# A change to a kernel

A Trainium2 kernel in raw Bass. Each change is traced through the code before it is run; then its result is given, and at the end why.

## The inputs

From the reference program:

~~~python
kernel_name = 'mk_vit_tower_postln_d1_tok_img768_r4_ba472e'
~~~

The reference program's inputs, by name, type and shape:

~~~text
x: float32 [16, 3, 112, 112]
L0_tok_W: float32 [192, 768]
L0_tok_b: float32 [192]
L0_attn_Wq: float32 [192, 192]
L0_attn_Wk: float32 [192, 192]
L0_attn_Wv: float32 [192, 192]
L0_attn_Wu: float32 [192, 192]
L0_attn_Wg: float32 [36, 192]
L0_attn_Wo: float32 [192, 192]
L0_attn_prior_mu: float32 [1, 1, 12, 16]
L0_attn_prior_log_tau: float32 [1, 1, 12, 1]
L0_ffn_gate_weight: float32 [16, 192]
L0_ffn_Wg: float32 [16, 768, 192]
L0_ffn_Wu: float32 [16, 768, 192]
L0_ffn_Wd: float32 [16, 192, 768]
L0_ffn_Ws_g: float32 [384, 192]
L0_ffn_Ws_u: float32 [384, 192]
L0_ffn_Ws_d: float32 [192, 384]
~~~

## The kernel

This version passes the check below. Parts that the changes do not touch are left out, as marked.

~~~python
from contextlib import ExitStack
import concourse.bass as bass
from concourse import mybir
ALU = mybir.AluOpType
ACT = mybir.ActivationFunctionType
AX_X = mybir.AxisListType.X
F32 = mybir.dt.float32
I32 = mybir.dt.int32
U32 = mybir.dt.uint32
F32R = mybir.dt.float32r
IMAGES, PATCH, SIDE = 16, 16, 7
L = SIDE * SIDE
TOKENS = IMAGES * L
PIX = 3 * PATCH * PATCH
D = 192
H, DH = 12, 16
TT = 2 * L
NT = TOKENS // TT
KX = PIX // 128
KP = KX // 2
DK = D // 2
KA, KB = 128, D - 128
E = 16
CAP = -(-TOKENS * 2 // E)
F = 4 * D
FK = F // 128
FS = F // 2
FSK = FS // 128
HALF = TOKENS // 2
QUART = HALF // 2
ROUNDS = -(-CAP // 8)
YT = 112
NY = TOKENS // YT
NY_DVE = 4
FH = FK // 2
WG, WB, WD, WE = 0, 2 * F, 3 * F, 3 * F + FK * D
EPS = 1e-5
Y_BANKS = (0, 1, 2, 5, 7, 3, 4)
RING = 4
WRING = 5
SBUFS = 3
SMALL = 4
HP = 32
HG, HR = 3, 4
NH = NT // 2
SEQ = (0, 2, 1, 3, 4, 6, 5, 7)
WARM = 2
QKT_BANKS = {1: 4, 2: 6}
C_ID, C_TRI, C_REV = 0, 128, 128 + TT
C_SLO = C_REV + CAP
C_SHI = C_SLO + 128
C_COS = C_SHI + 128
C_SIN = C_COS + DH
C_T = C_SIN + DH
C_RT = C_T + 1
C_NRT = C_RT + 1
C_EPS = C_NRT + 1
C_RTB = C_EPS + 1
C_N = C_RTB + NH * H
P_BA, P_BB, P_TAU, P_N = 0, 1, 2, 2 + H
QK, VU = 2 * D, 2 * D + 2 * H
def build(nc, x, w_patch, w_proj, w_o, params, mu, consts, token_no, w_gate, w_exp, ws_gu, ws_d, out):
    h1_dram = nc.dram_tensor("h1_rows", (TOKENS, D + KB), F32, kind="Internal").ap()
    y_dram = nc.dram_tensor("y_rows", (TOKENS, D), F32, kind="Internal").ap()
    with ExitStack() as ctx:
        def sb(name, shape, dt=F32):
            return ctx.enter_context(nc.sbuf_tensor(name, shape, dt))
        def sem(name):
            return ctx.enter_context(nc.semaphore(name))
        banks = [ctx.enter_context(nc.psum_tensor(f"banks{2 * i}{2 * i + 1}", [128, 2, 512], F32)) for i in range(4)]
        bank = [banks[i // 2][:, i % 2, :] for i in range(8)]
# ... lines 72 to 75 left out
        w_sb = sb("w_sb", [128, WRING, WE])
# ... lines 77 to 80 left out
        def sa(name, shape, dt=F32):
            return attention.enter_context(nc.sbuf_tensor(name, shape, dt))
# ... lines 83 to 109 left out
        def sproj(name, shape, dt=F32):
            return projections.enter_context(nc.sbuf_tensor(name, shape, dt))
# ... lines 112 to 114 left out
        wproj_sb = sproj("wproj_sb", [128, 2, QK + VU])
        projections.close()
        v3 = sa("v3", [TT, 2, (H + 1) * 3 * DH])
        pT = sa("pT", [TT, 2, HR, HG * TT])
# ... lines 119 to 126 left out
        mv1 = sa("mv1", [TT, SMALL, 5])
        attention.close()
        token_sb = sb("token_sb", [CAP, TOKENS])
        hsT = sb("hsT", [128, FSK, TOKENS])
# ... lines 131 to 133 left out
        top_idx = sb("top_idx", [48, 8 * ROUNDS], U32)
        top_row = sb("top_row", [48, CAP])
        top_T = sb("top_T", [CAP, 2, 48])
        pick = sb("pick", [CAP, 5, E])
        place = sb("place", [CAP, TOKENS])
        place_r = sb("place_r", [CAP, TOKENS], F32R)
        o_hi = sb("o_hi", [CAP, D], F32R)
        o_lo = sb("o_lo", [CAP, D], F32R)
        row_i = sb("row_i", [CAP, E], I32)
        score = sb("score", [CAP, E])
        xg = sb("xg", [CAP, RING, D + KB])
        xT = sb("xT", [KA, 2, 2 * CAP])
        silu_g = sb("silu_g", [128, 2, FH * CAP])
        hidT = sb("hidT", [128, 2, FH * CAP])
        hid_hi = sb("hid_hi", [128, 2, 2, FH * CAP], F32R)
        hid_lo = sb("hid_lo", [128, 2, 2, FH * CAP], F32R)
        wd_hi = sb("wd_hi", [128, 2, FK * D], F32R)
        wd_lo = sb("wd_lo", [128, 2, FK * D], F32R)
        o_exp = sb("o_exp", [CAP, 2, D])
        y_base = sb("y_base", [TT, 2, NT, D])
        y = sb("y", [YT, NY, D])
        bn2 = sb("bn2", [YT, NY, 6])
        mv2 = sb("mv2", [YT, NY, 2])
        std2 = sb("std2", [YT, 4, NY])
        y_n = sb("y_n", [YT, NY, D])
        consts_in, par_in, rest_in, wo_in, ws_in, mu_in_row = (sem(n) for n in (
            "consts_in", "par_in", "rest_in", "wo_in", "ws_in", "mu_in_row"))
        proj_in = [sem(f"proj_in{c}") for c in range(2)]
        wp_in = [sem(f"wp_in{c}") for c in range(KP)]
        x_in = [[sem(f"x_in{h}{c}") for c in range(KP)] for h in range(2)]
        h1_out = sem("h1_out")
        warm_ready, emb_a_done, emb_b_done, h0A_ready, h0B_ready, wv_ready = (sem(n) for n in (
            "warm_ready", "emb_a_done", "emb_b_done", "h0A_ready", "h0B_ready", "wv_ready"))
        tau_clip, tau_exp, tau_ready, qk_zero, es_zero = (sem(n) for n in (
            "tau_clip", "tau_exp", "tau_ready", "qk_zero", "es_zero"))
        qk_psum, vug_psum, qk_read, qk_ready, vug_ready, sq_ready, n2_ready, usum_done, u_read, s_ready, s_all = (
            sem(n) for n in ("qk_psum", "vug_psum", "qk_read", "qk_ready", "vug_ready", "sq_ready", "n2_ready",
                             "usum_done", "u_read", "s_ready", "s_all"))
        sT_psum, sT_sub, sT_exp, es_psum, es_ready, cum_done, cum_read = (sem(n) for n in (
            "sT_psum", "sT_sub", "sT_exp", "es_psum", "es_ready", "cum_done", "cum_read"))
        n2_clip, norm_sqrt, norm_ready, gate_ready, vcoef_ready, parts_ready, coef_ready = (sem(n) for n in (
            "n2_clip", "norm_sqrt", "norm_ready", "gate_ready", "vcoef_ready", "parts_ready", "coef_ready"))
        qkT_psum, qkT_ready, score_done, p_ready, v3_zero, v3_ready, att_psum, mix_ready = (sem(n) for n in (
            "qkT_psum", "qkT_ready", "score_done", "p_ready", "v3_zero", "v3_ready", "att_psum", "mix_ready"))
        att_ready, osq_ready, ovar_ready, ostd_ready, on_ready, oT_psum, oT_ready, wo_done = (sem(n) for n in (
            "att_ready", "osq_ready", "ovar_ready", "ostd_ready", "on_ready", "oT_psum", "oT_ready", "wo_done"))
        r1_var, r1_std, r1_ready, h1_ready, h1T_psum, h1T_ready = (sem(n) for n in (
            "r1_var", "r1_std", "r1_ready", "h1_ready", "h1T_psum", "h1T_ready"))
        top_max, top_left, up_s_ready = sem("top_max"), sem("top_left"), sem("up_s_ready")
        w_in = [sem(f"w_in{n}") for n in range(WRING)]
        xg_in = [sem(f"xg_in{n}") for n in range(RING)]
        logit_psum, logit_ready, shared_gu, silu_s_ready, hs_ready, top_ready, top_psum, topT_ready, rev_psum = (
            sem(n) for n in ("logit_psum", "logit_ready", "shared_gu", "silu_s_ready", "hs_ready", "top_ready",
                             "top_psum", "topT_ready", "rev_psum"))
        pick_ready, row_ready, score_ready, shared_y, base_ready, base_added, base_out, y_add, y_in = (
            sem(n) for n in ("pick_ready", "row_ready", "score_ready", "shared_y", "base_ready", "base_added",
                             "base_out", "y_add", "y_in"))
        x_psum, xT_ready, gu_done, silu_ready, h_ready, down_done, out_ready = (sem(n) for n in (
            "x_psum", "xT_ready", "gu_done", "silu_ready", "h_ready", "down_done", "out_ready"))
        o_hi_ready, o_lo_ready = sem("o_hi_ready"), sem("o_lo_ready")
        wd_hi_ready, wd_lo_ready, hid_hi_ready, hid_lo_ready = (sem(n) for n in (
            "wd_hi_ready", "wd_lo_ready", "hid_hi_ready", "hid_lo_ready"))
        tokens_in, hs_last, place_ready, last_psum, y_sum = (sem(n) for n in (
            "tokens_in", "hs_last", "place_ready", "last_psum", "y_sum"))
        y_var, y_std, y_rstd, y_norm, y_norm_act, y_out = (sem(n) for n in (
            "y_var", "y_std", "y_rstd", "y_norm", "y_norm_act", "y_out"))
        v_order, p_order, p_parts = sem("v_order"), sem("p_order"), sem("p_parts")
        ident = cst[:, C_ID:C_ID + 128]
        tri = cst[0:TT, C_TRI:C_TRI + TT]
        tri_mu = cst[0:TT + 1, C_TRI:C_TRI + TT]
        rev = cst[0:CAP, C_REV:C_REV + CAP]
        eps = cst[0:TT, C_EPS:C_EPS + 1]
        rt, nrt = cst[0:TT, C_RT:C_RT + 1], cst[0:TT, C_NRT:C_NRT + 1]
        def heads(ap, n=H):
            return ap.rearrange("p (h e) -> p h e", h=n)
        def by_tile(ap):
            return ap.rearrange("p (j h) -> p j h", j=NH)
        def tiles(g):
            return slice(g * NH, (g + 1) * NH)
        def cols(g):
            return slice(g * NH * H, (g + 1) * NH * H)
        def pair_tiles(p):
            return slice(SEQ[2 * p], SEQ[2 * p + 1] + 1, 2)
        def of_tile(j):
            return slice(j * TT, (j + 1) * TT)
        def r_bank(j):
            return bank[6 + j % 2]
        def m_bank(g):
            return bank[(2, 7)[g]]
        block = ctx.enter_context(nc.Block())
        @block.sync
        def _(sp):
            for c in range(KP):
                sp.dma_start(wp_sb[:, 2 * c:2 * c + 2, :], w_patch[:, 2 * c:2 * c + 2, :]).then_inc(wp_in[c], 16)
                sp.dma_start(x_sb[:, 0, 2 * c:2 * c + 2, :], x[0, c]).then_inc(x_in[0][c], 16)
            for part in (1, 0):
                sp.dma_start(wproj_sb[:, part, :], w_proj[part]).then_inc(proj_in[part], 16)
            sp.dma_start(cst[:, :], consts).then_inc(consts_in, 16)
            for c in range(KP):
                sp.dma_start(x_sb[:, 1, 2 * c:2 * c + 2, :], x[1, c]).then_inc(x_in[1][c], 16)
# ... lines 234 to 239 left out
            sp.dma_start(wsd_sb[:, :, :], ws_d).then_inc(ws_in, 16)
            for e in range(WRING):
                sp.dma_start(w_sb[:, e, :], w_exp[e]).then_inc(w_in[e], 16)
            for j in range(NT):
                sp.wait_ge(h1_ready, j + 1)
                sp.dma_start(h1_dram[j * TT:(j + 1) * TT, 0:D], h1[:, j, :]).then_inc(h1_out, 16)
                sp.dma_start(h1_dram[j * TT:(j + 1) * TT, D:D + KB], h1[:, j, KA:D]).then_inc(h1_out, 16)
            sp.dma_start(token_sb[:, :], token_no).then_inc(tokens_in, 16)
            sp.wait_ge(base_added, 1)
            sp.dma_start(y_dram.rearrange("(j p) d -> p j d", j=NT), y_base[:, 1, :, :]).then_inc(base_out, 16)
            for e in range(WRING, E):
                sp.wait_ge(down_done, e - WRING + 1)
                sp.dma_start(w_sb[:, e % WRING, :], w_exp[e]).then_inc(w_in[e % WRING], 16)
            sp.wait_ge(y_add, 16 * (E - 2))
            sp.dma_start(y[:, :, :], y_dram.rearrange("(p t) d -> p t d", t=NY)).then_inc(y_in, 16)
            out_rows = out.rearrange("(p t) d -> p t d", t=NY)
            for part, done in ((slice(0, NY_DVE), y_norm), (slice(NY_DVE, NY), y_norm_act)):
                sp.wait_ge(done, part.stop - part.start)
                sp.dma_start(out_rows[:, part, :], y_n[:, part, :]).then_inc(y_out, 16)
            sp.wait_ge(y_out, 32)
        @block.tensor
        def _(pe):
# ... lines 262 to 264 left out
            def keep_busy(n, b=2):
                for _ in range(n):
                    pe.matmul(bank[b][0:TT, 0:HALF], cst[:, 0:TT], cst[:, 0:HALF], start=True, stop=True)
# ... lines 268 to 278 left out
            def embed_b(h, c):
                if h and c == 0:
                    pe.wait_ge(h0B_ready, h)
                pe.wait_ge(x_in[h][c], 16)
                for k in (2 * c, 2 * c + 1):
                    for q in range(2):
                        last = pe.matmul(bank[1][q * KB:(q + 1) * KB, 0:QUART], wp_sb[:, k, KA:D],
                                         x_sb[:, h, k, q * QUART:(q + 1) * QUART], start=(k == 0), stop=(k == KX - 1))
                        if k == KX - 1:
                            last.then_inc(emb_b_done, 1)
# ... lines 289 to 304 left out
            def project(n):
# ... lines 306 to 308 left out
                for b, w0, cs in parts:
# ... lines 310 to 313 left out
                    pe.matmul(bank[4 + 2 * q + b][0:TT, 0:cs], h0TA[:, of_tile(j)], wproj_sb[:, 0, w0:w0 + cs],
                              start=False, stop=True).then_inc((qk_psum, vug_psum)[b], 1)
            def sum_u(p):
                pe.wait_ge(vug_ready, 2 * p + 2)
                if p == 0:
                    pe.wait_ge(mu_in_row, 16)
                else:
                    pe.wait_ge(u_read, p)
                for q in range(2):
                    last = pe.matmul(bank[3 if p < 3 else 7][0:TT, q * D:(q + 1) * D], tri_mu,
                                     vug[:, SEQ[2 * p + q], D:2 * D], start=True, stop=True)
                last.then_inc(usum_done, 1)
            def turn_s(g):
                pe.wait_ge(s_all, g + 1)
                if g:
                    pe.wait_ge(qkT_ready, 3)
                pe.transpose(m_bank(g)[0:NT * H, 0:TT], es_s[:, 1, :], ident[0:TT, 0:TT]).then_inc(sT_psum, 1)
            def turn_es(g):
                pe.wait_ge(sT_exp, g + 1)
                pe.transpose(m_bank(g)[0:TT, 128:128 + NT * H], sT[:, 2, :], ident[0:NT * H, 0:NT * H])\
                    .then_inc(es_psum, 1)
            def sum_es(g):
                pe.wait_ge(es_ready, g + 1)
                pe.matmul(m_bank(g)[0:TT, 256:256 + 2 * NH * H].rearrange("p (a b) -> p a b", a=2), tri,
                          es_s[:, :, cols(g)], start=True, stop=True).then_inc(cum_done, 1)
            def turn_qk(i):
                if i == 0:
# ... lines 341 to 400 left out
            def project_o(j):
# ... lines 402 to 415 left out
                pe.matmul(r_bank(j)[0:TT, D - 128:D], h0TB[:, j // NH, c0:c0 + TT],
                          cst[:, (C_SLO, C_SHI)[q]:(C_SLO, C_SHI)[q] + 128], start=False, stop=True).then_inc(wo_done, 1)
            def turn_h1(j):
                pe.wait_ge(h1_ready, j + 1)
                pe.wait_ge(p_ready, 2 * min(j + 5, NT))
                if j >= 1:
                    pe.wait_ge(h1T_ready, j)
                for c in range(2):
                    last = pe.transpose(bank[3][0:DK, c * TT:(c + 1) * TT], h1[:, j, c * DK:(c + 1) * DK],
                                        ident[0:TT, 0:TT])
                last.then_inc(h1T_psum, 1)
            def logits(j):
                pe.wait_ge(h1T_ready, j + 1)
                pe.wait_ge(h1_ready, min(j + 2, NT))
                for c in range(2):
                    last = pe.matmul(r_bank(j + 1)[0:64, D:D + TT], wgate_sb[:, c, :], h1T[:, c, of_tile(j)],
                                     start=(c == 0), stop=(c == 1))
                last.then_inc(logit_psum, 1)
            def shared_part(m, part):
                n, f = divmod(m, FSK)
                f0 = part * FS + f * 128
                for c in range(2):
                    last = pe.matmul(bank[4 * part + m % 2][:, 0:HALF], wsgu_sb[:, c, f0:f0 + 128],
                                     h1T[:, c, n * HALF:(n + 1) * HALF], start=(c == 0), stop=(c == 1))
                if part:
                    last.then_inc(shared_gu, 1)
            def shared(m):
                if m >= 2:
                    pe.wait_ge(up_s_ready, m - 1)
                shared_part(m, 0)
                shared_part(m, 1)
            def shared_down(j):
                pe.wait_ge(hs_ready, FSK if j < NT // 2 else 2 * FSK - 1)
                if j >= NT // 2:
                    pe.wait_ge(hs_last, 1)
# ... lines 451 to 552 left out
            pe.transpose(bank[3][0:CAP, 0:48], top_val[:, 0:CAP], ident[0:48, 0:48])
            pe.transpose(bank[3][0:CAP, 48:96], top_row[:, :], ident[0:48, 0:48]).then_inc(top_psum, 1)
            pe.wait_ge(topT_ready, 1)
            pe.matmul(bank[2][0:CAP, 0:2 * E], rev, top_T[:, :, 32:48], start=True, stop=True).then_inc(rev_psum, 1)
            for j in range(NT // 2, NT):
                shared_down(j)
            keep_busy(1, 0)
            def turn_x(e):
                pe.wait_ge(xg_in[e % RING], 16 * (e // RING + 1))
                if e >= 1:
                    pe.wait_ge(xT_ready, e)
                for c in range(2):
                    last = pe.transpose(bank[4][0:KA, c * CAP:(c + 1) * CAP], xg[:, e % RING, c * KA:(c + 1) * KA],
                                        ident[0:CAP, 0:CAP])
                last.then_inc(x_psum, 1)
            def gate_up_low(e):
                for h in range(2):
                    if e >= 1:
                        pe.wait_ge(h_ready, 2 * (e - 1) + h + 1)
                    for i in range(FH):
                        f0 = (h * FH + i) * 128
                        for part, rows in ((0, slice(0, KB)), (1, slice(KB, 2 * KB))):
                            pe.matmul(bank[2 * h + part][:, i * CAP:(i + 1) * CAP],
                                      w_sb[rows, e % WRING, WB + f0:WB + f0 + 128], xT[rows, e % 2, CAP:2 * CAP],
                                      start=(i == 0), stop=False)
            def gate_up(e, h):
                for i in range(FH):
                    f0 = (h * FH + i) * 128
                    for part in range(2):
                        last = pe.matmul(bank[2 * h + part][:, i * CAP:(i + 1) * CAP],
                                         w_sb[:, e % WRING, WG + part * F + f0:WG + part * F + f0 + 128],
                                         xT[:, e % 2, 0:CAP], start=False, stop=(i == FH - 1))
                last.then_inc(gu_done, 1)
            def down(e):
                pe.wait_ge(wd_lo_ready, e + 1)
                pe.wait_ge(hid_lo_ready, 2 * e + 2)
                if e >= 2:
                    pe.wait_ge(out_ready, e - 1)
                k = e % 2
                for m, (hid, w) in enumerate(((hid_hi, wd_hi), (hid_lo, wd_hi), (hid_hi, wd_lo))):
                    for f in range(FK):
                        last = pe.matmul(bank[5 + k][0:CAP, 0:D], hid[:, k, f // FH, f % FH * CAP:(f % FH + 1) * CAP],
                                         w[:, k, f * D:(f + 1) * D], start=(m == 0 and f == 0),
                                         stop=(m == 2 and f == FK - 1))
                last.then_inc(down_done, 1)
            turn_x(0)
            pe.wait_ge(row_ready, 1)
            for e in range(E):
                pe.wait_ge(w_in[e % WRING], 16 * (e // WRING + 1))
                pe.wait_ge(xT_ready, e + 1)
                gate_up_low(e)
                gate_up(e, 0)
                gate_up(e, 1)
                if e + 1 < E:
                    turn_x(e + 1)
                if e >= 1:
                    down(e - 1)
            down(E - 1)
            pe.wait_ge(place_ready, 2)
            pe.wait_ge(base_ready, NT)
            pe.wait_ge(o_hi_ready, 1)
            for t in range(NY):
                pe.matmul(bank[Y_BANKS[t]][0:YT, 0:D], place_r[:, t * YT:(t + 1) * YT], o_hi[:, :],
                          start=True, stop=False)
            pe.wait_ge(o_lo_ready, 1)
            for t in range(NY):
                pe.matmul(bank[Y_BANKS[t]][0:YT, 0:D], place_r[:, t * YT:(t + 1) * YT], o_lo[:, :],
                          start=False, stop=False)
            pe.wait_ge(out_ready, E)
            for t in range(NY):
                pe.matmul(bank[Y_BANKS[t]][0:YT, 0:D], place[:, t * YT:(t + 1) * YT], o_exp[:, (E - 1) % 2, :],
                          start=False, stop=True).then_inc(last_psum, 1)
        @block.scalar
        def _(act):
            act.dma_start(par[:, :], params).then_inc(par_in, 16)
            act.dma_start(mu_in[:, :], mu).then_inc(par_in, 16)
            def embedded_a(h):
                act.wait_ge(emb_a_done, h + 1)
                if h == 0:
                    act.wait_ge(par_in, 32)
                act.activation(h0TA[:, h * HALF:(h + 1) * HALF], bank[0][:, 0:HALF], ACT.Identity,
                               bias=par[:, P_BA:P_BA + 1]).then_inc(h0A_ready, 1)
            def copy_vug(n):
                act.wait_ge(vug_psum, n + 1)
                act.copy(vug[0:TT, SEQ[n], :], bank[5 + 2 * (n % 2)][0:TT, 0:VU]).then_inc(vug_ready, 1)
            def square(n):
                act.wait_ge(qk_ready, n + 1)
                if n >= 4:
                    act.wait_ge(n2_ready, n // 2 - 1)
                act.activation(heads(squares[:, n // 2 % 2, n % 2, :], 2 * H),
                               heads(qk[:, SEQ[n], :], 2 * H)[:, :, 0:DH], ACT.Square).then_inc(sq_ready, 1)
            def root_norm(g):
                act.wait_ge(n2_clip, g + 1)
                act.activation(rnorm[:, tiles(g), :], norm2[:, tiles(g), :], ACT.Sqrt).then_inc(norm_sqrt, 1)
            def tanh_gates(g):
                act.wait_ge(vug_ready, NH * (g + 1))
                act.activation(gates[:, tiles(g), :], vug[0:TT, tiles(g), 2 * D:VU], ACT.Tanh, scale=0.5)\
                    .then_inc(gate_ready, 1)
            def exp_s(g):
                act.wait_ge(sT_sub, g + 1)
                act.activation(sT[:, 2, :], sT[:, 1, :], ACT.Exp).then_inc(sT_exp, 1)
            def copy_qkT(i):
                act.wait_ge(qkT_psum, i + 1)
                if i >= 2:
                    act.wait_ge(score_done, HR * (i - 1))
                act.copy(qkT[:, i % 2, :, :], banks[QKT_BANKS.get(i, 0) // 2][:, :, 0:HG * TT]).then_inc(qkT_ready, 1)
            def square_o(j):
                act.wait_ge(att_ready, j + 1)
                if j >= 2:
                    act.wait_ge(ovar_ready, j - 1)
                act.activation(o_sq[:, j % 2, :], o_att[:, j % SMALL, :], ACT.Square).then_inc(osq_ready, 1)
            def root_o(j):
                act.wait_ge(ovar_ready, j + 1)
                act.activation(o_var[:, j % SMALL, H:2 * H], o_var[:, j % SMALL, 0:H], ACT.Sqrt, bias=eps,
                               scale=1.0 / DH).then_inc(ostd_ready, 1)
            def copy_oT(j):
                act.wait_ge(oT_psum, j + 1)
                if j >= 2:
                    act.wait_ge(wo_done, j - 1)
                act.copy(oT[:, j % 2, :], bank[2 if j else 6][0:DK, 0:2 * TT]).then_inc(oT_ready, 1)
            def root_r(j):
                act.wait_ge(r1_var, j + 1)
                act.activation(mv1[:, j % SMALL, 2:3], mv1[:, j % SMALL, 1:2], ACT.Sqrt, bias=eps).then_inc(r1_std, 1)
            def normalise_r(j):
                act.wait_ge(r1_ready, j + 1)
                act.activation(h1[:, j, :], r_bank(j)[0:TT, 0:D], ACT.Identity, bias=mv1[:, j % SMALL, 4:5],
                               scale=mv1[:, j % SMALL, 3:4]).then_inc(h1_ready, 1)
            def copy_h1T(j):
                act.wait_ge(h1T_psum, j + 1)
                act.copy(h1T[:, :, of_tile(j)], bank[3][0:DK, 0:2 * TT].rearrange("p (c t) -> p c t", c=2))\
                    .then_inc(h1T_ready, 1)
            def copy_logits(j):
                act.wait_ge(logit_psum, j + 1)
                rows = slice(j // NH * 32, j // NH * 32 + 32)
                act.copy(rank_in[rows, 0, of_tile(j % NH)], r_bank(j + 1)[rows, D:D + TT]).then_inc(logit_ready, 1)
            def silu_shared(m):
                act.wait_ge(shared_gu, m + 1)
                if m >= SBUFS:
                    act.wait_ge(hs_ready, m - SBUFS + 1)
                act.activation(silu_s[:, m % SBUFS, :], bank[m % 2][:, 0:HALF], ACT.Silu).then_inc(silu_s_ready, 1)
                act.copy(up_s[:, m % SBUFS, :], bank[4 + m % 2][:, 0:HALF]).then_inc(up_s_ready, 1)
            act.wait_ge(tau_clip, 1)
            act.activation(tau[:, 1, :], tau[:, 0, :], ACT.Exp).then_inc(tau_exp, 1)
# ... lines 696 to 747 left out
            def copy_base(j):
                act.wait_ge(shared_y, j + 1)
                act.copy(y_base[:, 0, j, :], bank[6 + j % 2][0:TT, 0:D]).then_inc(base_ready, 1)
            for m in range(2 * FSK):
                silu_shared(m)
                if FSK <= m < 2 * FSK - 1:
                    copy_base(2 * (m - FSK))
                    copy_base(2 * (m - FSK) + 1)
            act.wait_ge(top_psum, 1)
            act.copy(top_T[:, :, :].rearrange("p a b -> p (a b)"), bank[3][0:CAP, 0:96]).then_inc(topT_ready, 1)
            act.wait_ge(pick_ready, 1)
            act.activation(score[:, :], pick[:, 0, :], ACT.Sigmoid).then_inc(score_ready, 1)
            for j in range(NT // 2, NT - 1):
                copy_base(j)
            def copy_xT(e):
                act.wait_ge(x_psum, e + 1)
                if e >= 2:
                    act.wait_ge(gu_done, 2 * (e - 1))
                act.copy(xT[:, e % 2, :], bank[4][0:KA, 0:2 * CAP]).then_inc(xT_ready, 1)
            def silu_gate(e, h):
                act.wait_ge(gu_done, 2 * e + h + 1)
                if e >= 1:
                    act.wait_ge(h_ready, 2 * (e - 1) + h + 1)
                act.activation(silu_g[:, h, :], bank[2 * h][:, 0:FH * CAP], ACT.Silu).then_inc(silu_ready, 1)
            def upper_down(e):
                act.wait_ge(w_in[e % WRING], 16 * (e // WRING + 1))
                if e >= 2:
                    act.wait_ge(down_done, e - 1)
                act.copy(wd_hi[:, e % 2, :], w_sb[:, e % WRING, WD:WE]).then_inc(wd_hi_ready, 1)
            def upper_hidden(e, h):
                act.wait_ge(h_ready, 2 * e + h + 1)
                if e >= 2:
                    act.wait_ge(down_done, e - 1)
                act.copy(hid_hi[:, e % 2, h, :], hidT[:, h, :]).then_inc(hid_hi_ready, 1)
            copy_xT(0)
            copy_base(NT - 1)
            for e in range(E):
                upper_down(e)
                silu_gate(e, 0)
                silu_gate(e, 1)
                if e + 1 < E:
                    copy_xT(e + 1)
                upper_hidden(e, 0)
                upper_hidden(e, 1)
            act.wait_ge(out_ready, E - 1)
            act.copy(o_hi[:, :], o_exp[:, (E - 2) % 2, :]).then_inc(o_hi_ready, 1)
            act.wait_ge(y_var, 1)
            act.activation(std2[:, 1, :], std2[:, 0, :], ACT.Sqrt).then_inc(y_std, 1)
            act.wait_ge(y_rstd, 1)
            for t in range(NY_DVE, NY):
                act.activation(y_n[:, t, :], y[:, t, :], ACT.Identity, bias=std2[:, 3, t:t + 1],
                               scale=std2[:, 2, t:t + 1]).then_inc(y_norm_act, 1)
        @block.gpsimd
        def _(pool):
            pool.memset(qk[:, :, :], 0.0).then_inc(qk_zero, 1)
            pool.wait_ge(qk_zero, 1)
            def add_rope(n):
                pool.wait_ge(qk_read, n + 1)
                pool.tensor_tensor(heads(qk[:, SEQ[n], :], 2 * H)[:, :, 0:DH], heads(rope_a[:, n % 2, :], 2 * H),
                                   heads(rope_b[:, n % 2, :], 2 * H), ALU.add).then_inc(qk_ready, 1)
            def scale_v(g):
                pool.wait_ge(es_ready, g + 1)
                pool.wait_ge(norm_ready, g + 1)
                rk = norm2[:, tiles(g), H:2 * H]
                pool.tensor_tensor(by_tile(vcoef[:, cols(g), 0]), by_tile(es_s[:, 0, cols(g)]), rk, ALU.mult)
                pool.tensor_tensor(by_tile(vcoef[:, cols(g), 1]), by_tile(es_s[:, 1, cols(g)]), rk, ALU.mult)
                pool.tensor_copy(by_tile(vcoef[:, cols(g), 2]), rk).then_inc(vcoef_ready, 1)
            def spread_v(j):
# ... lines 816 to 835 left out
            def clip_norm(g):
                pool.wait_ge(n2_ready, 2 * g + 2)
                pool.tensor_scalar(norm2[:, tiles(g), :], norm2[:, tiles(g), :], 1e-24, None, ALU.max).then_inc(n2_clip, 1)
            def gate_parts(g):
                pool.wait_ge(gate_ready, g + 1)
# ... lines 841 to 850 left out
                pool.wait_ge(p_parts, 3 * g + 2)
                pool.tensor_tensor(by_tile(c1), by_tile(c), rq, ALU.mult).then_inc(p_parts, 1)
                pool.tensor_tensor(e, a, by_rt, ALU.mult)
                pool.wait_ge(p_parts, 3 * g + 3)
                pool.tensor_tensor(coef[:, cols(g), 1], c1, by_rt, ALU.mult).then_inc(parts_ready, 1)
            for n in range(4):
                add_rope(n)
# ... lines 858 to 878 left out
            for m in range(2 * FSK - 1):
# ... lines 880 to 882 left out
                pool.tensor_tensor(hsT[:, f, n * HALF:(n + 1) * HALF], silu_s[:, m % SBUFS, :], up_s[:, m % SBUFS, :],
                                   ALU.mult).then_inc(hs_ready, 1)
            pool.wait_ge(h1_out, 32 * NT)
            pool.wait_ge(row_ready, 1)
            def gather(e):
                k = e % RING
                pool.indirect_dma_start(xg[:, k, :], None, h1_dram,
                                        bass.IndirectOffsetOnAxis(ap=row_i[:, e:e + 1], axis=0)).then_inc(xg_in[k], 16)
# ... lines 891 to 895 left out
            for e in range(E - 2):
                if e + RING < E:
                    pool.wait_ge(x_psum, e + 1)
                    gather(e + RING)
                pool.wait_ge(out_ready, e + 1)
                if e >= 1:
                    pool.wait_ge(y_add, 16 * e)
                pool.indirect_dma_start(y_dram, bass.IndirectOffsetOnAxis(ap=row_i[:, e:e + 1], axis=0),
                                        o_exp[:, e % 2, :], None, compute_op=ALU.add).then_inc(y_add, 16)
        @block.vector
        def _(dve):
            order = [0]
            def link(ins):
                order[0] += 1
                ins.then_inc(v_order, 1)
                dve.wait_ge(v_order, order[0])
# ... lines 912 to 920 left out
            def embedded_b(h):
                dve.wait_ge(emb_b_done, 2 * (h + 1))
                dve.tensor_scalar(h0TB[:, h, :], bank[1][:, 0:QUART], par[:, P_BB:P_BB + 1], None, ALU.add)\
                    .then_inc(h0B_ready, 1)
# ... lines 925 to 934 left out
            def rope(n):
# ... lines 936 to 947 left out
                dve.tensor_tensor(b[:, :, hd:DH], src[:, :, 0:hd],
                                  sin[:, :, hd:DH].broadcast_to([TT, 2 * H, hd]), ALU.mult).then_inc(qk_read, 1)
            def sum_squares(p):
                dve.wait_ge(sq_ready, 2 * p + 2)
                dve.tensor_reduce(norm2[:, pair_tiles(p), :],
                                  squares[:, p % 2, :, :].rearrange("p j (h e) -> p j h e", e=DH), AX_X, ALU.add)\
                    .then_inc(n2_ready, 1)
            def dot_u(p):
                dve.wait_ge(usum_done, p + 1)
                dve.tensor_tensor(u_bar[:, :, :], bank[3 if p < 3 else 7][0:TT, 0:2 * D].rearrange("p (j d) -> p j d", j=2),
                                  vug[0:TT, pair_tiles(p), D:2 * D], ALU.mult).then_inc(u_read, 1)
                dve.wait_ge(u_read, p + 1)
                dve.tensor_reduce(s_raw[:, pair_tiles(p), :], u_bar[:, :, :].rearrange("p j (h e) -> p j h e", e=DH),
                                  AX_X, ALU.add).then_inc(s_ready, 1)
            def scale_s(g):
                dve.wait_ge(s_ready, 2 * g + 2)
                dve.tensor_tensor(by_tile(es_s[:, 1, cols(g)]), s_raw[:, tiles(g), :],
                                  tau[:, 2, :].rearrange("p (o h) -> p o h", o=1).broadcast_to([TT, NH, H]), ALU.mult)\
                    .then_inc(s_all, 1)
            def shift_s(g):
                dve.wait_ge(sT_psum, g + 1)
                sT_ps = m_bank(g)[0:NT * H, 0:TT].rearrange("p (i l) -> p i l", i=2)
                link(dve.tensor_reduce(s_max[:, :], sT_ps, AX_X, ALU.max))
                dve.tensor_tensor(sT[:, 1, :].rearrange("p (i l) -> p i l", i=2), sT_ps,
                                  s_max[:, :].rearrange("p (i o) -> p i o", o=1).broadcast_to([NT * H, 2, L]),
                                  ALU.subtract).then_inc(sT_sub, 1)
            def copy_es(g):
                dve.wait_ge(es_psum, g + 1)
                at = 128 + g * NH * H
                dve.tensor_copy(es_s[:, 0, cols(g)], m_bank(g)[0:TT, at:at + NH * H]).then_inc(es_ready, 1)
            def invert_norm(g):
                dve.wait_ge(norm_sqrt, g + 1)
                dve.reciprocal(norm2[:, tiles(g), :], rnorm[:, tiles(g), :]).then_inc(norm_ready, 1)
            def copy_cum(g):
                dve.wait_ge(cum_done, g + 1)
                dve.tensor_copy(cum[:, :, cols(g)], m_bank(g)[0:TT, 256:256 + 2 * NH * H]
                                .rearrange("p (a b) -> p a b", a=2)).then_inc(cum_read, 1)
            def coefficients(g):
                a, c1, e, b, d, sums = (small[:, n, cols(g)] for n in (0, 2, 3, 4, 5, 6))
                dve.wait_ge(cum_read, g + 1)
                link(dve.tensor_scalar(sums, cum[:, 0, cols(g)], 1e-12, None, ALU.add))
                dve.reciprocal(b, sums)
                dve.wait_ge(parts_ready, g + 1)
                link(dve.tensor_tensor(d, coef[:, cols(g), 1], cum[:, 1, cols(g)], ALU.mult))
                dve.tensor_tensor(coef[:, cols(g), 0], a, b, ALU.mult)
                dve.scalar_tensor_tensor(coef[:, cols(g), 2], d, nrt, e, ALU.mult, ALU.subtract).then_inc(coef_ready, 1)
            def mask(i):
                dve.wait_ge(score_done, HR * (i + 1))
                if i >= 2:
                    dve.wait_ge(att_psum, i - 1)
                for b in range(2):
                    dve.tensor_tensor(pT[:, i % 2, 2 * b:2 * b + 2, :].rearrange("p r (g t) -> p r g t", g=HG),
                                      banks[b][0:TT, :, 0:HG * TT].rearrange("p r (g t) -> p r g t", g=HG),
                                      tri.rearrange("p (r g t) -> p r g t", r=1, g=1).broadcast_to([TT, 2, HG, TT]),
                                      ALU.mult).then_inc(p_ready, 1)
            def combine(j):
                dve.wait_ge(att_psum, j + 1)
# ... lines 1005 to 1009 left out
                dve.tensor_tensor(mix[:, j % 2, :].rearrange("p (g h e) -> p g h e", g=2, e=DH),
                                  banks[2][0:TT, :, 0:n * DH].rearrange("p g (h e) -> p g h e", e=DH),
                                  coef[:, j * H:(j + 1) * H, :].rearrange("p (g h) (c o) -> p g (h c) o", g=2, o=1)
                                  .broadcast_to([TT, 2, n, DH]), ALU.mult).then_inc(mix_ready, 1)
            def variance_o(j):
                dve.wait_ge(osq_ready, j + 1)
                dve.tensor_reduce(o_var[:, j % SMALL, 0:H], heads(o_sq[:, j % 2, :]), AX_X, ALU.add).then_inc(ovar_ready, 1)
            def normalise_o(j):
                dve.wait_ge(ostd_ready, j + 1)
                link(dve.reciprocal(o_var[:, j % SMALL, 2 * H:3 * H], o_var[:, j % SMALL, H:2 * H]))
                if j >= SMALL:
                    dve.wait_ge(oT_psum, j - SMALL + 1)
                dve.tensor_tensor(heads(o_n[:, j % SMALL, :]), heads(o_att[:, j % SMALL, :]),
                                  o_var[:, j % SMALL, 2 * H:3 * H].rearrange("p (h o) -> p h o", o=1)
                                  .broadcast_to([TT, H, DH]), ALU.mult).then_inc(on_ready, 1)
            def variance_r(j):
                dve.wait_ge(wo_done, j + 1)
                link(dve.bn_stats(bn1[:, j % SMALL, :], r_bank(j)[0:TT, 0:D]))
                dve.bn_aggr(mv1[:, j % SMALL, 0:2], bn1[:, j % SMALL, :]).then_inc(r1_var, 1)
            def scale_r(j):
                dve.wait_ge(r1_std, j + 1)
                link(dve.reciprocal(mv1[:, j % SMALL, 3:4], mv1[:, j % SMALL, 2:3]))
                dve.scalar_tensor_tensor(mv1[:, j % SMALL, 4:5], mv1[:, j % SMALL, 0:1], -1.0, mv1[:, j % SMALL, 3:4],
                                         ALU.mult, ALU.mult).then_inc(r1_ready, 1)
            dve.wait_ge(consts_in, 16)
            link(dve.tensor_scalar(tau[:, 0, :], tau[:, 1, :], cst[0:TT, C_T:C_T + 1], -float(DH) ** 0.5, ALU.add, ALU.mult))
# ... lines 1036 to 1093 left out
            def left(n):
                return rank_in[0:48, n % 3, :]
            def find(n):
                eight = slice(8 * n, 8 * n + 8)
                return dve.max_index(top_idx[:, eight], top_val[:, eight], left(n))
            for n in range(ROUNDS):
                eight = slice(8 * n, 8 * n + 8)
                dve.max(top_val[:, eight], left(n)).then_inc(top_max, 1)
                if n >= 1:
                    find(n - 1)
# ... lines 1104 to 1109 left out
            link(dve.tensor_copy(top_row[:, :], top_idx[:, 0:CAP]))
            dve.tensor_scalar(top_row[32:48, :], top_row[32:48, :], float(HALF), None, ALU.add).then_inc(top_ready, 1)
            dve.wait_ge(silu_s_ready, 2 * FSK)
            dve.wait_ge(up_s_ready, 2 * FSK)
            dve.tensor_tensor(hsT[:, FSK - 1, HALF:TOKENS], silu_s[:, (2 * FSK - 1) % SBUFS, :],
                              up_s[:, (2 * FSK - 1) % SBUFS, :], ALU.mult).then_inc(hs_last, 1)
            dve.wait_ge(rev_psum, 1)
            va, ia = top_T[:, 0, 0:E], top_T[:, 1, 0:E]
            vb, ib = bank[2][0:CAP, 0:E], bank[2][0:CAP, E:2 * E]
            dve.tensor_tensor(pick[:, 0, :], va, vb, ALU.max).then_inc(pick_ready, 1)
            dve.tensor_tensor(pick[:, 1, :], va, vb, ALU.is_ge)
            link(dve.tensor_tensor(pick[:, 2, :], ia, ib, ALU.subtract))
            link(dve.tensor_tensor(pick[:, 3, :], pick[:, 2, :], pick[:, 1, :], ALU.mult))
            link(dve.tensor_tensor(pick[:, 4, :], pick[:, 3, :], ib, ALU.add))
            dve.tensor_copy(row_i[:, :], pick[:, 4, :]).then_inc(row_ready, 1)
            dve.wait_ge(tokens_in, 16)
            dve.tensor_scalar(place_r[:, :], token_sb[:, :], pick[:, 4, E - 2:E - 1], None, ALU.is_equal)\
                .then_inc(place_ready, 1)
            dve.tensor_scalar(place[:, :], token_sb[:, :], pick[:, 4, E - 1:E], None, ALU.is_equal)\
                .then_inc(place_ready, 1)
            def gated(e, h):
                dve.wait_ge(silu_ready, 2 * e + h + 1)
                if e >= 1:
                    dve.wait_ge(hid_lo_ready, 2 * (e - 1) + h + 1)
                dve.tensor_tensor(hidT[:, h, :], silu_g[:, h, :], bank[2 * h + 1][:, 0:FH * CAP], ALU.mult)\
                    .then_inc(h_ready, 1)
            def lower_down(e):
                dve.wait_ge(wd_hi_ready, e + 1)
                dve.tensor_tensor(wd_lo[:, e % 2, :], w_sb[:, e % WRING, WD:WE], wd_hi[:, e % 2, :].bitcast(F32),
                                  ALU.subtract).then_inc(wd_lo_ready, 1)
            def lower_hidden(e, h):
                dve.wait_ge(hid_hi_ready, 2 * e + h + 1)
                dve.tensor_tensor(hid_lo[:, e % 2, h, :], hidT[:, h, :], hid_hi[:, e % 2, h, :].bitcast(F32),
                                  ALU.subtract).then_inc(hid_lo_ready, 1)
            def weigh(e):
                dve.wait_ge(down_done, e + 1)
                if e >= 2:
                    dve.wait_ge(y_add, 16 * (e - 1))
                dve.tensor_scalar(o_exp[:, e % 2, :], bank[5 + e % 2][0:CAP, 0:D], score[:, e:e + 1], None,
                                  ALU.mult).then_inc(out_ready, 1)
            dve.wait_ge(score_ready, 1)
            for e in range(E):
                lower_down(e)
                gated(e, 0)
                gated(e, 1)
                lower_hidden(e, 0)
                lower_hidden(e, 1)
                if e >= 1:
                    weigh(e - 1)
            dve.wait_ge(o_hi_ready, 1)
            dve.tensor_tensor(o_lo[:, :], o_exp[:, (E - 2) % 2, :], o_hi[:, :].bitcast(F32), ALU.subtract)\
                .then_inc(o_lo_ready, 1)
            weigh(E - 1)
            dve.wait_ge(y_in, 16)
            for t in range(NY + 1):
                if t < NY:
                    dve.wait_ge(last_psum, t + 1)
                    dve.tensor_tensor(y[:, t, :], y[:, t, :], bank[Y_BANKS[t]][0:YT, 0:D], ALU.add).then_inc(y_sum, 1)
                if t >= 1:
                    dve.wait_ge(y_sum, t)
# ... lines 1170 to 1173 left out
            link(last)
            dve.tensor_scalar(std2[:, 0, :], mv2[:, :, 1], EPS, None, ALU.add).then_inc(y_var, 1)
            dve.wait_ge(y_std, 1)
            link(dve.reciprocal(std2[:, 2, :], std2[:, 1, :]))
            dve.scalar_tensor_tensor(std2[:, 3, :], mv2[:, :, 0], -1.0, std2[:, 2, :], ALU.mult, ALU.mult)\
                .then_inc(y_rstd, 1)
            for t in range(NY_DVE):
                dve.tensor_scalar(y_n[:, t, :], y[:, t, :], mv2[:, t, 0:1], std2[:, 2, t:t + 1],
                                  ALU.subtract, ALU.mult).then_inc(y_norm, 1)
def constants():
    import numpy as np
# ... lines 1185 to 1207 left out
    def halves(w):
        return w.reshape(2, DK, -1).transpose(1, 0, 2)
# ... lines 1210 to 1228 left out
    for part, name in enumerate(("L0_ffn_Wg", "L0_ffn_Wu")):
# ... lines 1230 to 1237 left out
def kernel(**inputs):
# ... lines 1239 to 1243 left out
    args = [nc.dram_tensor(k, v.shape, mybir.dt.from_np(v.dtype), kind="ExternalInput").ap() for k, v in arrays.items()]
    out = nc.dram_tensor("out", (TOKENS, D), F32, kind="ExternalOutput").ap()
# ... lines 1246 to 1249 left out
~~~

## The check

Each version is built for the chip and then run in the instruction-level simulator with its race detector on. The run must end, and the outputs must be finite and agree with the reference within bounds. A version can fail by a data race, a semaphore race, a deadlock, NaN or inf, wrong values, a read of memory that it has not written, or a refusal by the build. The simulator fills memory that was never written with NaN and refuses most reads of bytes that still belong to an earlier tile. The race detector takes semaphore waits and drains, with what follows from them, as order. Queue order serves between TensorE's matmuls and transposes, except in the row-tile case below; on another engine it does not order a compute instruction's write after an earlier compute instruction's read, whatever the distance. It also counts as data races, when nothing orders them, two engines on one PSUM bank and 32-partition quadrant, reads included; two matmuls from different row tiles of one tiling mode into one bank and quadrant; and two Pool instructions in which different Q7 cores both read or both write the same 16 partitions, the cores being counted from each operand's start partition. A wait on an engine's compute instruction covers its earlier compute instructions. Most reads of SBUF or PSUM bytes last written under another tensor's name are refused, padding included.

## Change 1, to the kernel above

~~~diff
--- before.py
+++ after.py
@@ -32,10 +32,10 @@
 YT = 112
 NY = TOKENS // YT
 NY_DVE = 4
-FH = FK // 2
 WG, WB, WD, WE = 0, 2 * F, 3 * F, 3 * F + FK * D
 EPS = 1e-5
-Y_BANKS = (0, 1, 2, 5, 7, 3, 4)
+Y_BANKS = (0, 1, 2, 3, 4, 5, 6)
+BATCHES = [(0,)] + [(e, e + 1) for e in range(1, E - 1, 2)] + [(E - 1,)]
 RING = 4
 WRING = 5
 SBUFS = 3
@@ -143,10 +143,10 @@
         score = sb("score", [CAP, E])
         xg = sb("xg", [CAP, RING, D + KB])
         xT = sb("xT", [KA, 2, 2 * CAP])
-        silu_g = sb("silu_g", [128, 2, FH * CAP])
-        hidT = sb("hidT", [128, 2, FH * CAP])
-        hid_hi = sb("hid_hi", [128, 2, 2, FH * CAP], F32R)
-        hid_lo = sb("hid_lo", [128, 2, 2, FH * CAP], F32R)
+        silu_g = sb("silu_g", [128, FK * CAP])
+        hidT = sb("hidT", [128, FK * CAP])
+        hid_hi = sb("hid_hi", [128, 2, FK * CAP], F32R)
+        hid_lo = sb("hid_lo", [128, 2, FK * CAP], F32R)
         wd_hi = sb("wd_hi", [128, 2, FK * D], F32R)
         wd_lo = sb("wd_lo", [128, 2, FK * D], F32R)
         o_exp = sb("o_exp", [CAP, 2, D])
@@ -188,8 +188,8 @@
         pick_ready, row_ready, score_ready, shared_y, base_ready, base_added, base_out, y_add, y_in = (
             sem(n) for n in ("pick_ready", "row_ready", "score_ready", "shared_y", "base_ready", "base_added",
                              "base_out", "y_add", "y_in"))
-        x_psum, xT_ready, gu_done, silu_ready, h_ready, down_done, out_ready = (sem(n) for n in (
-            "x_psum", "xT_ready", "gu_done", "silu_ready", "h_ready", "down_done", "out_ready"))
+        x_psum, xT_ready, gu_done, gu_rest, silu_ready, h_ready, down_done, out_ready = (sem(n) for n in (
+            "x_psum", "xT_ready", "gu_done", "gu_rest", "silu_ready", "h_ready", "down_done", "out_ready"))
         o_hi_ready, o_lo_ready = sem("o_hi_ready"), sem("o_lo_ready")
         wd_hi_ready, wd_lo_ready, hid_hi_ready, hid_lo_ready = (sem(n) for n in (
             "wd_hi_ready", "wd_lo_ready", "hid_hi_ready", "hid_lo_ready"))
@@ -218,6 +218,25 @@
             return slice(j * TT, (j + 1) * TT)
         def r_bank(j):
             return bank[6 + j % 2]
+        def group(e, h):
+            cut = 3 if e in BATCHES[0] + BATCHES[-1] else FK - 1
+            return (0, cut) if h == 0 else (cut, FK)
+        def hidden(e, h):
+            return slice(group(e, h)[0] * CAP, group(e, h)[1] * CAP)
+        def gate_at(e, f, up=0, n=1):
+            if e in BATCHES[0] + BATCHES[-1]:
+                b, c = f // 3, f % 3
+            elif f < FK - 1:
+                b, c = (e + 1) % 2, f
+            else:
+                b, c = 2, (e + 1) % 2
+            return bank[b + 3 * up][:, c * CAP:(c + n) * CAP]
+        def group_at(e, h, up):
+            return gate_at(e, group(e, h)[0], up, group(e, h)[1] - group(e, h)[0])
+        def x_bank(e):
+            return bank[5] if e < 2 else bank[7]
+        def down_bank(e):
+            return bank[6] if e < E - 1 else bank[7]
         def m_bank(g):
             return bank[(2, 7)[g]]
         block = ctx.enter_context(nc.Block())
@@ -562,51 +581,57 @@
                 if e >= 1:
                     pe.wait_ge(xT_ready, e)
                 for c in range(2):
-                    last = pe.transpose(bank[4][0:KA, c * CAP:(c + 1) * CAP], xg[:, e % RING, c * KA:(c + 1) * KA],
+                    last = pe.transpose(x_bank(e)[0:KA, c * CAP:(c + 1) * CAP], xg[:, e % RING, c * KA:(c + 1) * KA],
                                         ident[0:CAP, 0:CAP])
                 last.then_inc(x_psum, 1)
             def gate_up_low(e):
-                for h in range(2):
-                    if e >= 1:
-                        pe.wait_ge(h_ready, 2 * (e - 1) + h + 1)
-                    for i in range(FH):
-                        f0 = (h * FH + i) * 128
-                        for part, rows in ((0, slice(0, KB)), (1, slice(KB, 2 * KB))):
-                            pe.matmul(bank[2 * h + part][:, i * CAP:(i + 1) * CAP],
-                                      w_sb[rows, e % WRING, WB + f0:WB + f0 + 128], xT[rows, e % 2, CAP:2 * CAP],
-                                      start=(i == 0), stop=False)
-            def gate_up(e, h):
-                for i in range(FH):
-                    f0 = (h * FH + i) * 128
-                    for part in range(2):
-                        last = pe.matmul(bank[2 * h + part][:, i * CAP:(i + 1) * CAP],
-                                         w_sb[:, e % WRING, WG + part * F + f0:WG + part * F + f0 + 128],
-                                         xT[:, e % 2, 0:CAP], start=False, stop=(i == FH - 1))
-                last.then_inc(gu_done, 1)
+                pe.wait_ge(w_in[e % WRING], 16 * (e // WRING + 1))
+                pe.wait_ge(xT_ready, e + 1)
+                if e >= 1:
+                    pe.wait_ge(h_ready, max(2 * (e - 1), 1))
+                for f in range(FK):
+                    if e % 2 and f == group(e, 1)[0]:
+                        pe.wait_ge(h_ready, 2 * e)
+                    first = f == 0 or f == group(e, 1)[0] and (e % 2 == 1 or e == 0)
+                    for up, rows in ((0, slice(0, KB)), (1, slice(KB, 2 * KB))):
+                        pe.matmul(gate_at(e, f, up), w_sb[rows, e % WRING, WB + f * 128:WB + (f + 1) * 128],
+                                  xT[rows, e % 2, CAP:2 * CAP], start=first, stop=False)
+            def gate_up(e, h, close=True):
+                f0, f1 = group(e, h)
+                for f in range(f0, f1):
+                    for up in range(2):
+                        w0 = WG + up * F + f * 128
+                        last = pe.matmul(gate_at(e, f, up), w_sb[:, e % WRING, w0:w0 + 128], xT[:, e % 2, 0:CAP],
+                                         start=False, stop=(close and f == f1 - 1))
+                last.then_inc((gu_done, gu_rest)[h], 1)
             def down(e):
                 pe.wait_ge(wd_lo_ready, e + 1)
                 pe.wait_ge(hid_lo_ready, 2 * e + 2)
-                if e >= 2:
-                    pe.wait_ge(out_ready, e - 1)
+                if 1 <= e < E - 1:
+                    pe.wait_ge(out_ready, e)
                 k = e % 2
                 for m, (hid, w) in enumerate(((hid_hi, wd_hi), (hid_lo, wd_hi), (hid_hi, wd_lo))):
                     for f in range(FK):
-                        last = pe.matmul(bank[5 + k][0:CAP, 0:D], hid[:, k, f // FH, f % FH * CAP:(f % FH + 1) * CAP],
+                        last = pe.matmul(down_bank(e)[0:CAP, 0:D], hid[:, k, f * CAP:(f + 1) * CAP],
                                          w[:, k, f * D:(f + 1) * D], start=(m == 0 and f == 0),
                                          stop=(m == 2 and f == FK - 1))
                 last.then_inc(down_done, 1)
             turn_x(0)
             pe.wait_ge(row_ready, 1)
-            for e in range(E):
-                pe.wait_ge(w_in[e % WRING], 16 * (e // WRING + 1))
-                pe.wait_ge(xT_ready, e + 1)
-                gate_up_low(e)
-                gate_up(e, 0)
-                gate_up(e, 1)
-                if e + 1 < E:
-                    turn_x(e + 1)
-                if e >= 1:
-                    down(e - 1)
+            for batch in BATCHES:
+                for e in batch:
+                    gate_up_low(e)
+                for e in batch:
+                    gate_up(e, 0)
+                    if e == 0:
+                        turn_x(1)
+                    if e == batch[0]:
+                        for other in batch:
+                            gate_up(other, 1, other == batch[-1])
+                    if e + 2 < E:
+                        turn_x(e + 2)
+                    if e >= 1:
+                        down(e - 1)
             down(E - 1)
             pe.wait_ge(place_ready, 2)
             pe.wait_ge(base_ready, NT)
@@ -762,13 +787,17 @@
             def copy_xT(e):
                 act.wait_ge(x_psum, e + 1)
                 if e >= 2:
-                    act.wait_ge(gu_done, 2 * (e - 1))
-                act.copy(xT[:, e % 2, :], bank[4][0:KA, 0:2 * CAP]).then_inc(xT_ready, 1)
+                    act.wait_ge(gu_done, e - 1)
+                    act.wait_ge(gu_rest, e - 1)
+                act.copy(xT[:, e % 2, :], x_bank(e)[0:KA, 0:2 * CAP]).then_inc(xT_ready, 1)
             def silu_gate(e, h):
-                act.wait_ge(gu_done, 2 * e + h + 1)
+                if h == 0:
+                    act.wait_ge(gu_done, e + 1)
+                else:
+                    act.wait_ge(gu_rest, e + 2 if e % 2 and e < E - 1 else e + 1)
                 if e >= 1:
-                    act.wait_ge(h_ready, 2 * (e - 1) + h + 1)
-                act.activation(silu_g[:, h, :], bank[2 * h][:, 0:FH * CAP], ACT.Silu).then_inc(silu_ready, 1)
+                    act.wait_ge(h_ready, 2 * e)
+                act.activation(silu_g[:, hidden(e, h)], group_at(e, h, 0), ACT.Silu).then_inc(silu_ready, 1)
             def upper_down(e):
                 act.wait_ge(w_in[e % WRING], 16 * (e // WRING + 1))
                 if e >= 2:
@@ -778,17 +807,19 @@
                 act.wait_ge(h_ready, 2 * e + h + 1)
                 if e >= 2:
                     act.wait_ge(down_done, e - 1)
-                act.copy(hid_hi[:, e % 2, h, :], hidT[:, h, :]).then_inc(hid_hi_ready, 1)
+                act.copy(hid_hi[:, e % 2, hidden(e, h)], hidT[:, hidden(e, h)]).then_inc(hid_hi_ready, 1)
             copy_xT(0)
             copy_base(NT - 1)
             for e in range(E):
                 upper_down(e)
                 silu_gate(e, 0)
+                if e == 0:
+                    copy_xT(1)
                 silu_gate(e, 1)
-                if e + 1 < E:
-                    copy_xT(e + 1)
-                upper_hidden(e, 0)
-                upper_hidden(e, 1)
+                if e + 2 < E:
+                    copy_xT(e + 2)
+                for h in range(2):
+                    upper_hidden(e, h)
             act.wait_ge(out_ready, E - 1)
             act.copy(o_hi[:, :], o_exp[:, (E - 2) % 2, :]).then_inc(o_hi_ready, 1)
             act.wait_ge(y_var, 1)
@@ -1130,8 +1161,8 @@
             def gated(e, h):
                 dve.wait_ge(silu_ready, 2 * e + h + 1)
                 if e >= 1:
-                    dve.wait_ge(hid_lo_ready, 2 * (e - 1) + h + 1)
-                dve.tensor_tensor(hidT[:, h, :], silu_g[:, h, :], bank[2 * h + 1][:, 0:FH * CAP], ALU.mult)\
+                    dve.wait_ge(hid_lo_ready, 2 * e)
+                dve.tensor_tensor(hidT[:, hidden(e, h)], silu_g[:, hidden(e, h)], group_at(e, h, 1), ALU.mult)\
                     .then_inc(h_ready, 1)
             def lower_down(e):
                 dve.wait_ge(wd_hi_ready, e + 1)
@@ -1139,13 +1170,14 @@
                                   ALU.subtract).then_inc(wd_lo_ready, 1)
             def lower_hidden(e, h):
                 dve.wait_ge(hid_hi_ready, 2 * e + h + 1)
-                dve.tensor_tensor(hid_lo[:, e % 2, h, :], hidT[:, h, :], hid_hi[:, e % 2, h, :].bitcast(F32),
+                dve.tensor_tensor(hid_lo[:, e % 2, hidden(e, h)], hidT[:, hidden(e, h)],
+                                  hid_hi[:, e % 2, hidden(e, h)].bitcast(F32),
                                   ALU.subtract).then_inc(hid_lo_ready, 1)
             def weigh(e):
                 dve.wait_ge(down_done, e + 1)
                 if e >= 2:
                     dve.wait_ge(y_add, 16 * (e - 1))
-                dve.tensor_scalar(o_exp[:, e % 2, :], bank[5 + e % 2][0:CAP, 0:D], score[:, e:e + 1], None,
+                dve.tensor_scalar(o_exp[:, e % 2, :], down_bank(e)[0:CAP, 0:D], score[:, e:e + 1], None,
                                   ALU.mult).then_inc(out_ready, 1)
             dve.wait_ge(score_ready, 1)
             for e in range(E):
~~~

### Trace

1. Hunks in order.
- Constants: `FH` is dropped, `Y_BANKS` becomes 0..6, and `BATCHES` = (0,), (1,2), ..., (13,14), (15,).
- SBUF: `silu_g`, `hidT`, `hid_hi` and `hid_lo` lose the half dimension. 2*3*98 = 6*98 = 588 columns, so the size is equal.
- Semaphore `gu_rest` is added.
- Helpers `group`, `hidden`, `gate_at`, `group_at`, `x_bank` and `down_bank` are added.
- PE: `turn_x` uses bank 5 for e<2, else 7. `gate_up_low`, `gate_up`, `down` and the expert loop are rewritten.
- ACT: `copy_xT` and `silu_gate` waits, `hidden` slices, and `copy_xT(e+2)` moved.
- DVE: `gated`, `lower_hidden` and `weigh` get new slices, waits and banks.

2. Shapes. Experts 0 and 15 have groups (0,3) and (3,6), gates in banks 0 and 1, ups in 3 and 4, 294 columns each. Experts 1..14 have groups (0,5) and (5,6). Odd ones use banks 0/3 and even ones 1/4, 490 of 512 columns. Chunk 5 sits in banks 2/5 at column 0 (odd) or 98 (even). `hidden(e, h)` gives 0:490 and 490:588, which matches `group_at`. The two groups cover all 588 columns of `hid_hi` and `hid_lo` that `down` reads. No printed use of `FH` remains. The listed semaphores total about 134, below the 256 on the core, of which some are reserved.

3. Does `turn_x(0)` hit bank 5 while ACT still reads it? `shared_part(5, 1)` wrote bank 5 and `act.copy(up_s...)` reads it. PE passes `pe.wait_ge(hs_last, 1)` in `shared_down(4)`, and DVE issues that product after `dve.wait_ge(up_s_ready, 2 * FSK)` = 6. Ordered. The same chain frees banks 0, 1 and 4. Bank 3 was read by the `top_T` copy (`topT_ready`). Bank 2 was read by the DVE pick, and `row_ready` covers that.

4. Banks 6 and 7 against the base copies. `turn_x(2)` writes bank 7 after `xT_ready` >= 2, which is `copy_xT(1)`. On ACT this follows `copy_base(NT - 1)`, and a wait on an engine's compute instruction covers its earlier compute instructions. `down(0)` writes bank 6 after `hid_lo_ready` 2, hence after `upper_hidden(0, 1)`, later than `copy_base(6)`. Both are ordered.

5. First trips of PE. `low(0)` starts banks 0/3 at f=0 and 1/4 at f=3 (`e == 0`). `gate_up(0,0)` makes gu_done 1. `turn_x(1)` waits xT_ready 1, so bank 5 has been read. `gate_up(0,1)` makes gu_rest 1, then `turn_x(2)` waits xT_ready 2. ACT runs `silu_gate(0,0)` (gu_done 1), `copy_xT(1)` (x_psum 2), `silu_gate(0,1)` (gu_rest 1) and `copy_xT(2)` (x_psum 3). Every one of these is fed by an earlier PE step.

6. Batch (1,2). `low(1)` waits xT_ready 2 and h_ready 1. `gated(0,0)` is done, so banks 0 and 3 are free. At f=5 it waits h_ready 2 and starts banks 2/5. Bank 5's last reader was `copy_xT(1)`, covered by xT_ready 2. `low(2)` waits xT_ready 3 and h_ready 2, freeing banks 1/4.
Does expert 2's chunk 5, with `start=False`, add to stale data? The Trainium skill's PSUM page says the first-matmul flag clears the bits of the whole 2 KiB bank on the written quadrants, and a later write overwrites where the bit is clear. `low(1)` cleared bank 2, and columns 98..195 have not been written since. It overwrites, as do f=1..4 behind f=0. No second start reaches bank 2 before both chunks are consumed.

7. Reads of the shared bank 2/5. After `gate_up(1,0)` (gu_done 2), `gate_up(1,1)` and `gate_up(2,1)` bring gu_rest to 2 and 3. `silu_gate(1,1)` waits e+2 = 3, so PE has finished both writes before ACT reads bank 2. DVE follows through `silu_ready`. `silu_gate(2,1)` waits 3. The next bank 2 write is `low(3)` at f=5, which waits h_ready 6 = `gated(2,1)`. Meanwhile `gate_up(2,0)` writes banks 1/4 while ACT and DVE read 0/3. The missing stop on `gate_up(1,1,False)` has no effect on data, and the reader waits for the closing one.

8. Row tiles. Low matmuls from rows 0:64 write only banks 0..2 and those from rows 64:128 only 3..5, so no bank takes two row tiles of that mode from them.

9. Is xT overwritten early? `copy_xT(e)` waits gu_done e-1 and gu_rest e-1. gu_rest increments run in expert order 0,1,2,3..., so both halves of e-2 are finished. For e=4 that means `gate_up(2,0)` (gu_done 3) and `gate_up(2,1)` (gu_rest 3). `turn_x(e)` on bank 7 waits xT_ready e, after the preceding copy.

10. Middle trip for a cycle: batch (5,6). `low(6)` needs xT_ready 7 = `copy_xT(6)` in ACT trip 4. That needs x_psum 7 (`turn_x(6)` in PE trip 4), gu_done 5, gu_rest 5, and `silu_gate(4,1)`. Before it, `upper_down(4)` needs down_done 3, given in PE trip 3. `low(5)` at f=5 waits h_ready 10 = `gated(4,1)`, whose DVE predecessor `weigh(2)` needs `down(2)`, PE trip 3. Its y_add wait is 16, from scatter 0. `w_exp[6]` loads after down_done 2. `gather(6)` is issued in Pool trip 2 after out_ready 2. Nothing waits on a later item of its own chain.

11. `down(e)` reuses bank 6 for e < E - 1, and there, from e = 1 on, the wait `out_ready` >= e is `weigh(e-1)`, in DVE trip e. `down(e)` is issued in PE trip e+1, so it is satisfiable. hid and wd slots keep the `down_done` e-1 waits. `hidT` is guarded by `hid_lo_ready` 2e, which also covers ACT's read through `hid_hi_ready`. `silu_g` is guarded by h_ready 2e.

12. Last trips. `low(15)` waits h_ready 28 for banks 0/3 (expert 13). At f=3, e odd, it waits 30 for 1/4 (expert 14) and starts there. `silu_gate(15,1)` waits gu_rest 16, the total. `down(15)` writes bank 7, whose reader `copy_xT(15)` is covered by xT_ready 16. `turn_x(16)` is excluded by `e + 2 < E`.

13. Output. The Y matmuls write banks 0..6 after `o_hi_ready`, which follows out_ready 15, so `weigh(14)` has read bank 6. `weigh(15)` reads bank 7, outside `Y_BANKS`. The gate banks were released by hid_lo_ready 32. DVE reads bank t after last_psum t+1 while PE writes later banks.

14. Left-out lines (`shared_down` body, initial gathers) are partly unseen. The printed `copy_base` shows banks 6/7, and nothing printed contradicts the chains above.

15. Weighing: no fault was found. The riskiest new access is the shared bank 2/5, closed by `act.wait_ge(gu_rest, e + 2 ...)` and `pe.wait_ge(h_ready, 2 * e)`. Next is bank 5 for `turn_x(0)`, closed by `hs_last`. The forecast is that this version passes.

Verdict before the run: it passes the check (chance of passing: 88 in 100).

### Result

The version passed the check. It also gave the right result on a Trainium2 chip.

## Why change 1 passed

A near version failed with a data race:

~~~text
PsumBankConflict: PSUM bank conflict (core 0): PE WRITE(banks01) and the earlier PE WRITE(banks01) both use PSUM bank 1, partitions 0-31, and nothing orders them: the earlier instruction is PE instruction #471 and engine PE is only synchronized with PE instructions through #467. PSUM collision: two Tensor Engine matmuls from different row tiles (stationary operands at SBUF partitions 64 and 0, tiling mode 64x128) write the same PSUM bank quadrant (partitions 0-127 and 0-127) without ordering. The PE array runs different row tiles of one tiling mode concurrently; on trn2 this is NRT error 1004 (PSUM_COLLISION) at 4 or more fp32 columns per matmul and silently wrong sums at 1-2 columns.
[cut]
~~~

From that version to this one (the hunks that bear on the fault; 11 others are left out):

~~~diff
--- before.py
+++ after.py
@@ -220,10 +219,19 @@
         def r_bank(j):
             return bank[6 + j % 2]
-        def gate_at(e, f):
-            c = f % FH * CAP
-            return bank[e % 2 * GROUPS + f // FH][:, c:c + CAP]
-        def up_at(e, f):
-            c = (FH + f % FH) * CAP
-            return bank[e % 2 * GROUPS + f // FH][:, c:c + CAP]
+        def group(e, h):
+            cut = 3 if e in BATCHES[0] + BATCHES[-1] else FK - 1
+            return (0, cut) if h == 0 else (cut, FK)
+        def hidden(e, h):
+            return slice(group(e, h)[0] * CAP, group(e, h)[1] * CAP)
+        def gate_at(e, f, up=0, n=1):
+            if e in BATCHES[0] + BATCHES[-1]:
+                b, c = f // 3, f % 3
+            elif f < FK - 1:
+                b, c = (e + 1) % 2, f
+            else:
+                b, c = 2, (e + 1) % 2
+            return bank[b + 3 * up][:, c * CAP:(c + n) * CAP]
+        def group_at(e, h, up):
+            return gate_at(e, group(e, h)[0], up, group(e, h)[1] - group(e, h)[0])
         def x_bank(e):
             return bank[5] if e < 2 else bank[7]
@@ -580,22 +588,24 @@
                 pe.wait_ge(w_in[e % WRING], 16 * (e // WRING + 1))
                 pe.wait_ge(xT_ready, e + 1)
-                if e >= 2:
-                    pe.wait_ge(h_ready, GROUPS * (e - 1))
+                if e >= 1:
+                    pe.wait_ge(h_ready, max(2 * (e - 1), 1))
                 for f in range(FK):
-                    u = (f + FH) % FK
-                    pe.matmul(gate_at(e, f), w_sb[0:KB, e % WRING, WB + f * 128:WB + (f + 1) * 128],
-                              xT[0:KB, e % 2, CAP:2 * CAP], start=(f == 0), stop=False)
-                    pe.matmul(up_at(e, u), w_sb[KB:2 * KB, e % WRING, WB + u * 128:WB + (u + 1) * 128],
-                              xT[KB:2 * KB, e % 2, CAP:2 * CAP], start=(u in (FH, 2 * FH)), stop=False)
-            def gate_up(e, h):
-                for f in range(h * FH, (h + 1) * FH):
-                    for part, at in ((0, gate_at), (1, up_at)):
-                        w0 = WG + part * F + f * 128
-                        last = pe.matmul(at(e, f), w_sb[:, e % WRING, w0:w0 + 128], xT[:, e % 2, 0:CAP],
-                                         start=False, stop=(part == 1 and f == (h + 1) * FH - 1))
-                last.then_inc(gu_done, 1)
+                    if e % 2 and f == group(e, 1)[0]:
+                        pe.wait_ge(h_ready, 2 * e)
+                    first = f == 0 or f == group(e, 1)[0] and (e % 2 == 1 or e == 0)
+                    for up, rows in ((0, slice(0, KB)), (1, slice(KB, 2 * KB))):
+                        pe.matmul(gate_at(e, f, up), w_sb[rows, e % WRING, WB + f * 128:WB + (f + 1) * 128],
+                                  xT[rows, e % 2, CAP:2 * CAP], start=first, stop=False)
+            def gate_up(e, h, close=True):
+                f0, f1 = group(e, h)
+                for f in range(f0, f1):
+                    for up in range(2):
+                        w0 = WG + up * F + f * 128
+                        last = pe.matmul(gate_at(e, f, up), w_sb[:, e % WRING, w0:w0 + 128], xT[:, e % 2, 0:CAP],
+                                         start=False, stop=(close and f == f1 - 1))
+                last.then_inc((gu_done, gu_rest)[h], 1)
             def down(e):
                 pe.wait_ge(wd_lo_ready, e + 1)
-                pe.wait_ge(hid_lo_ready, GROUPS * (e + 1))
+                pe.wait_ge(hid_lo_ready, 2 * e + 2)
                 if 1 <= e < E - 1:
                     pe.wait_ge(out_ready, e)
~~~

The tightest place is `gate_up_low`. Its K = 64 matmuls take row tile 0 (`slice(0, KB)`) for gates and row tile 64 for ups, with nothing between them. `return bank[b + 3 * up][:, c * CAP:(c + n) * CAP]` with b in 0..2 keeps gates in banks 0..2 and ups in 3..5, so no bank takes both row tiles from them.

The near version put both in `e % 2 * GROUPS + f // FH`, with FH = 2 (inferred, as its value is not printed: FH = 3 would end the ups at column 588, past the 512 of a bank), and shifted ups by `u = (f + FH) % FK`. Gates f = 0, 1 used bank 0 while ups u = 2, 3 used bank 1. Gate f = 2 then wrote bank 1 from row tile 0. The message names bank 1, partitions 64 and 0 and mode 64x128. The pair is likely up 2 or 3 against gate 2 of an even expert, probably expert 0; the message does not name the source lines.

The deciding rule is in the message, and the PSUM page agrees: different row tiles of one tiling mode may not write one bank and quadrant unordered. Queue order does not cover this.

The shared chunk 5 banks hold because only the odd expert starts them. `act.wait_ge(gu_rest, e + 2 ...)` holds the read until both experts have written, and `pe.wait_ge(h_ready, 2 * e)` holds the next start.

The trace in hindsight. The forecast was right. Step 8 decided it: gates from rows 0:64 in banks 0..2, ups from rows 64:128 in banks 3..5, exactly what the near version lacked. Steps 6 and 7 closed the other real risk: one start clears bank 2, expert 2's chunk overwrites at column 98, and `silu_gate(1, 1)` waits for gu_rest 3. Recounting gives 134 semaphores, h_ready 6 before `low(3)` restarts banks 2/5, and h_ready 28 and 30 in `low(15)`. Step 14 admits the unseen `shared_down` body and initial gathers; the simulator pass settles that they bring no reported race there, and the chip result was also right.

To carry over. When small-K matmuls from two row tiles are moved to new PSUM banks, list the bank and row tile of each matmul in issue order, and check that no bank and quadrant takes both row tiles of one tiling mode without a wait that covers the earlier one, or an explicit drain, between them.
